# A change to a kernel

A Trainium2 kernel in raw Bass. Each change is traced through the code before it is run; then its result is given, and at the end why.

## The inputs

From the reference program:

~~~python
kernel_name = 'mk_adj_ffn_d1_adj_r2_6849b8'
~~~

The reference program's inputs, by name, type and shape:

~~~text
x: float32 [8, 1024, 128]
adj: int32 [1024, 1024]
L0_gnn_W: float32 [128, 128]
L0_gnn_a: float32 [256, 1]
L0_ffn_Wq_pk: float32 [128, 1024]
L0_ffn_pk_keys: float32 [2, 128, 8, 64]
L0_ffn_Wq: float32 [128, 1024]
L0_ffn_keys_table: float32 [131072, 128]
L0_ffn_values_table: float32 [131072, 128]
L0_ffn_Wo: float32 [1024, 128]
~~~

## The kernel

This version passes the check below. Parts that the changes do not touch are left out, as marked.

~~~python
from contextlib import ExitStack
import concourse.bass as bass
from concourse import mybir
ALU = mybir.AluOpType
ACT = mybir.ActivationFunctionType
F32 = mybir.dt.float32
BF16 = mybir.dt.bfloat16
I32 = mybir.dt.int32
U32 = mybir.dt.uint32
U8 = mybir.dt.uint8
AX_X = mybir.AxisListType.X
P = 128
BATCH = 8
N = 1024
TILES = N // P
HEADS = 8
DK = 64
TOPK = 16
NUM_KV = P * P
KV = 2 * P
KV_BYTES = 4 * KV
RING = 4
UNITS = TILES
PE_ROWS = 8
EPS = 1e-5
ALPHA = 0.2
EDGE = 256
LEAD = 2
SUMMED = UNITS - LEAD
FAR = (3, 7)
NEAR = (0, 4)
SETS = FAR + NEAR
NEAR_UNITS = 4
FAR_ROW = TOPK - 1
LOADED = 32
HIDDEN = 8
BIG = 1e30
TAKEN = -3e38
STAIRS = [(0, 1, 16), (1, 1, 8), (2, 2, 5), (4, 4, 3), (8, 8, 1)]
CAND = sum(i * j for _, i, j in STAIRS)
def gat_and_product_key_attention(nc, x, adj, W, WT, a, WqpkT, keysT, Wq, table, Wo, out):
    with ExitStack() as ctx:
        def sb(name, shape, dt=F32):
            return ctx.enter_context(nc.sbuf_tensor(name, shape, dt))
        def bank(name, shape):
            return ctx.enter_context(nc.psum_tensor(name, shape, F32))
        def sem(name):
            return ctx.enter_context(nc.semaphore(name))
        ident = sb("ident", [P, P])
        causal = sb("causal", [P, P])
        rank_u = sb("rank_u", [P, CAND], U32)
# ... lines 52 to 95 left out
        wgt = sb("wgt", [P, UNITS, TOPK])
        idx = sb("idx", [P, UNITS, TOPK], U32)
        ring = sb("ring", [P, RING, TOPK, KV])
        far = sb("far", [P, len(SETS), KV])
        far_at = sb("far_at", [P, len(SETS)], U32)
        far_row = sb("far_row", [1, len(SETS), P], U32)
        part = sb("part", [P, KV])
        kv = sb("kv", [P, TILES, KV])
        diag = sb("diag", [P, PE_ROWS, P])
# ... lines 105 to 172 left out
        wgt_ready = sem("wgt_ready")
        rows_summed = sem("rows_summed")
        diag_ready = sem("diag_ready")
        pw_mm = sem("pw_mm")
# ... lines 177 to 189 left out
        act_mark = sem("act_mark")
        dve_mark = sem("dve_mark")
        table_bytes = table.bitcast(U8).rearrange("r d -> (r d)")
        def gathered(n, t):
            return n * (TOPK - PE_ROWS - (t in SETS)) * 16 + (TOPK - PE_ROWS) * 16
        HALVES = [1 + (t >= 4) for t in range(TILES)]
        HALVES_ALL = sum(HALVES)
        def halves(n, t):
            return n * HALVES_ALL + sum(HALVES[:t])
# ... lines 199 to 204 left out
        def _(sp):
# ... lines 206 to 214 left out
            def stores(b):
                for t in range(TILES):
                    sp.wait_ge(y_added, b * HEADS * UNITS + (HEADS - 1) * UNITS + t + 1)
                    sp.sem_inc(sp_mark, 1)
                    src = acc[:, bass.ds(b % 2, 1), t * P:(t + 1) * P].rearrange("p o n -> p (o n)")
                    dst_ = out[bass.ds(b, 1), t * P:(t + 1) * P, :].rearrange("o p n -> (o p) n")
                    sp.dma_start(dst_, src).then_inc(out_dma, 16)
            def load(b):
                sp.wait_ge(g_xn, b * TILES)
                sp.sem_inc(sp_mark, 1)
                sp.dma_start(xin[:], x[bass.ds(b, 1)].rearrange("o (t p) d -> (o p) t d", p=P)) \
                    .then_inc(x_dma, 16)
            def far_begin(n, i):
                sp.wait_ge(idx_ready, n * UNITS + SETS[i] + 1)
                sp.sem_inc(sp_mark, 1)
                with nc.allow_non_contiguous_dma(reason="one table address of each token"):
                    sp.dma_start(far_row[0:1, i, :], far_at[:, i:i + 1]).then_inc(far_row_dma[i], 16)
            def far_fetch(n, i, stop=P):
                sp.wait_ge(far_row_dma[i], n * 16)
                sp.sem_inc(sp_mark, 1)
                if not (isinstance(n, int) and n == 1):
                    sp.wait_ge(rows_summed, (n - 1) * UNITS + SETS[i] + 1)
                    sp.sem_inc(sp_mark, 1)
                for q in range(0, stop, LOADED):
                    _, at = nc.values_load_multi_w_load_instructions(
                        far_row[0:1, i, q:q + LOADED], engines=[mybir.EngineType.SP],
                        min_val=0, max_val=(HEADS * NUM_KV - 1) * KV_BYTES,
                        skip_runtime_bounds_check_because="made of two positions below 128 and a head below 8")
                    for j in range(LOADED):
                        sp.dma_start(far[q + j:q + j + 1, i, :].bitcast(U8), table_bytes[bass.ds(at[j], KV_BYTES)]) \
                            .then_inc(far_dma[i], 16)
            last_set = len(FAR) - 1
            def far_sets(n, sets, final=False):
                for i in sets:
                    if i < last_set:
                        far_begin(n, i + 1)
                    elif not final:
                        far_begin(n + 1, 0)
                    far_fetch(n, i)
            def turn(b):
                far_sets((b + 1) * HEADS, range(0, last_set))
                stores(b)
                far_sets((b + 1) * HEADS, range(last_set, last_set + 1))
            load(1)
            far_begin(1, last_set + 1)
            far_fetch(1, last_set + 1)
            far_begin(1, 0)
            far_begin(1, last_set + 2)
            far_fetch(1, 0)
            far_begin(1, 1)
            far_fetch(1, last_set + 2, P - LOADED)
            far_begin(2, 0)
            far_fetch(1, 1)
            with sp.Fori(2, HEADS) as h:
                far_sets(h, range(len(FAR)))
            with sp.Fori(0, BATCH - 2) as b:
                load(b + 2)
                turn(b)
                with sp.Fori(1, HEADS) as h:
                    far_sets((b + 1) * HEADS + h, range(len(FAR)))
            turn(BATCH - 2)
            with sp.Fori(1, HEADS - 1) as h:
                far_sets((BATCH - 1) * HEADS + h, range(len(FAR)))
            far_sets(BATCH * HEADS - 1, range(len(FAR)), True)
            stores(BATCH - 1)
            sp.wait_ge(out_dma, BATCH * TILES * 16)
        @block.gpsimd
        def _(pool):
            nc.gpsimd.memset(ident[:], 0.0).then_inc(consts, 1)
            nc.gpsimd.memset(causal[:], 0.0).then_inc(consts, 1)
            nc.gpsimd.iota(rank_u[:], pattern=[[1, CAND]], base=0, channel_multiplier=0).then_inc(consts, 1)
            for h in range(HEADS):
                nc.gpsimd.memset(head_row[:, h:h + 1], float(h * NUM_KV)).then_inc(consts, 1)
            pool.wait_ge(consts, 3 + HEADS)
            nc.gpsimd.affine_select(out=ident[:], in_=ident[:], compare_op=ALU.not_equal, fill=1.0,
                                    base=0, pattern=[[-1, P]], channel_multiplier=1).then_inc(consts, 1)
            nc.gpsimd.affine_select(out=causal[:], in_=causal[:], compare_op=ALU.is_ge, fill=-BIG,
                                    base=0, pattern=[[-1, P]], channel_multiplier=1).then_inc(consts, 1)
            def gathers(t, first=False):
                for k in range(TOPK if first or t not in SETS else FAR_ROW):
                    pool.indirect_dma_start(
                        out=ring[:, t % RING, k, :], out_offset=None, in_=table,
                        in_offset=bass.IndirectOffsetOnAxis(ap=idx[:, t, k:k + 1], axis=0)) \
                        .then_inc(pe_rows_dma[t] if k < PE_ROWS else dve_rows_dma[t], 16)
            for t in range(UNITS):
                pool.wait_ge(idx_ready, t + 1)
                if t == 0:
                    pool.wait_ge(pk_mm, 4)
                if t >= RING:
                    pool.wait_ge(rows_summed, t - RING + 1)
                gathers(t, True)
            with pool.Fori(1, BATCH * HEADS) as n:
                for t in range(UNITS):
                    pool.wait_ge(idx_ready, n * UNITS + t + 1)
                    pool.wait_ge(rows_summed, n * UNITS + t - RING + 1)
                    pool.sem_inc(pool_mark, 1)
                    gathers(t)
        @block.scalar
        def _(act):
            def projection(bn):
                act.wait_ge(hvar, bn + 1)
                nc.scalar.activation(rstd[:], mv[:, :, 1], ACT.Sqrt).then_inc(hstd, 1)
                for c in range(2):
                    act.wait_ge(hn_tp, 2 * bn + c + 1)
                    nc.scalar.copy(hnT[:, c * 512:(c + 1) * 512], ps_p[:, c, :]).then_inc(hnT_copied, 1)
                for t in range(TILES):
                    act.wait_ge(wh_mm, TILES * bn + t + 1)
                    nc.scalar.copy(wh[:, t, :], ps_p[:, t % 2, 0:P + 1]).then_inc(wh_copied, 1)
                for c in range(2):
                    act.wait_ge(dst_mm, 2 * bn + c + 1)
                    nc.scalar.copy(dst[:, c * 512:(c + 1) * 512], ps_p[:, c, :]).then_inc(dst_copied, 1)
            def graph_exp(g):
                act.wait_ge(g_edge, (g + 1) * (1 + N // EDGE))
                nc.scalar.activation(hn[:], edge[:], ACT.Exp, bias=row[:, R_NM:R_NM + 1],
                                     accum_out=row[:, R_SUM:R_SUM + 1]).then_inc(g_exp, 1)
            def graph_copy(g):
                for c in range(2):
                    act.wait_ge(g_tp, 2 * g + c + 1)
                    nc.scalar.copy(hnT[:, c * 512:(c + 1) * 512], ps_p[:, c, :]).then_inc(g_tp_copied, 1)
            def graph_elu(g):
                act.wait_ge(g_neg, g + 1)
                nc.scalar.activation(hneg[:], hneg[:], ACT.Exp).then_inc(g_elu, 1)
            def graph_sqrt(g):
                act.wait_ge(g_var, g + 1)
                nc.scalar.activation(row[:, R_STD:R_STD + 1], row[:, R_STD:R_STD + 1], ACT.Sqrt).then_inc(g_std, 1)
            def graph_keep(bn, it, g):
                act.wait_ge(g_xnT, g + 1)
                act.sem_inc(act_mark, 1)
                nc.scalar.copy(xnT[:, bass.ds(bn % 2, 1), bass.ds(it * P, P)].rearrange("p o n -> p (o n)"),
                               ps_t[:, 1, :]).then_inc(g_xnT_copied, 1)
            def choose_begin(b, a_unit, t):
                if not isinstance(a_unit, int) or a_unit >= 2:
                    act.wait_ge(q_mm, a_unit - 1)
                act.wait_ge(g_xnT_copied, b * TILES + t + 1)
                act.sem_inc(act_mark, 1)
                nc.scalar.copy(xt[:, t % 2, :],
                               xnT[:, bass.ds(b % 2, 1), t * P:(t + 1) * P].rearrange("p o n -> p (o n)")) \
                    .then_inc(xt_copied, 1)
            def choose_query(a_unit, t):
                act.wait_ge(q_mm, a_unit + 1)
                nc.scalar.mul(qT[:, t * P:(t + 1) * P], ps_t[:, 2, :], float(P) ** -0.5).then_inc(q_copied, 1)
            def choose_softmax(a_unit):
                act.wait_ge(top_ready, a_unit + 1)
                nc.scalar.activation(ew[:], top[:], ACT.Exp, bias=ntop[:, 0:1],
                                     accum_out=ewsum[:, 0:1]).then_inc(exp_top, 1)
            def query_weights(h, heads_done):
                act.wait_ge(q_mm, heads_done * UNITS)
                act.sem_inc(act_mark, 1)
                nc.scalar.copy(wq_cur[:], wq[:, bass.ds(h, 1), :].rearrange("p o n -> p (o n)")) \
                    .then_inc(wq_copied, 1)
            def diagonals(n, t):
                act.wait_ge(pw_mm, n * UNITS + t)
                act.wait_ge(wgt_ready, n * UNITS + t + 1)
                for k in range(PE_ROWS):
                    nc.scalar.mul(diag[:, k, :], ident[:], wgt[:, t, k:k + 1]).then_inc(diag_ready, 1)
            def attend_begin(n, t):
                act.wait_ge(k_tp, n * UNITS + t + 1)
                nc.scalar.copy(kT[:, t * P:(t + 1) * P], ps_t[:, 0, :]).then_inc(k_copied, 1)
            def attend_exp(n, t):
                cols = (t + 1) * P
                act.wait_ge(max_ready, n * UNITS + t + 1)
                nc.scalar.activation(prob[:, 0:cols], ps_s[:, 0:cols], ACT.Exp, bias=nmax[:, 0:1],
                                     accum_out=psum_row[:, 0:1]).then_inc(p_exp, 1)
            def attend_turned(n, t):
                cols = (t + 1) * P
                for c in range(HALVES[t]):
                    m = min(512, cols - 512 * c)
                    act.wait_ge(p_tp, halves(n, t) + c + 1)
                    nc.scalar.copy(probT[:, c * 512:c * 512 + m], ps_p[:, c, 0:m]).then_inc(p_copied, 1)
            def attend_out(n, t):
                act.wait_ge(o_mm, n * UNITS + t + 1)
                nc.scalar.copy(oT[:], oT_ps).then_inc(o_copied, 1)
            def near_begin(n, i):
                act.wait_ge(idx_ready, n * UNITS + SETS[i] + 1)
                act.sem_inc(act_mark, 1)
                with nc.allow_non_contiguous_dma(reason="one table address of each token"):
                    act.dma_start(far_row[0:1, i, :], far_at[:, i:i + 1]).then_inc(far_row_dma[i], 16)
            def near_load(n, i, part):
                if part in (0, NEAR_UNITS - 1):
                    act.wait_ge(far_row_dma[i], n * 16)
                    act.sem_inc(act_mark, 1)
                    act.wait_ge(rows_summed, (n - 1) * UNITS + SETS[i] + 1)
                    act.sem_inc(act_mark, 1)
                q = part * LOADED
                _, at = nc.values_load_multi_w_load_instructions(
                    far_row[0:1, i, q:q + LOADED], engines=[mybir.EngineType.Activation],
                    min_val=0, max_val=(HEADS * NUM_KV - 1) * KV_BYTES,
                    skip_runtime_bounds_check_because="made of two positions below 128 and a head below 8")
                return at
            def near_rows(i, part, at, rows):
                for j in rows:
                    q = part * LOADED + j
                    act.dma_start(far[q:q + 1, i, :].bitcast(U8), table_bytes[bass.ds(at[j], KV_BYTES)]) \
                        .then_inc(far_dma[i], 16)
            act.wait_ge(aux_mm, 1)
            nc.scalar.copy(w_ext[:, P:P + 1], wh_ps[:, 0:1]).then_inc(aux_copied, 1)
            nc.scalar.copy(w_dst[:], wh_ps[:, 1:P + 1]).then_inc(aux_copied, 1)
            projection(0)
            for g in range(4):
                act.wait_ge(pk_mm, g + 1)
                nc.scalar.copy(pk[:].rearrange("p h s n -> p (h s n)")[:, g * 512:(g + 1) * 512],
                               ps_s[:, g % 2 * 512:(g % 2 + 1) * 512]).then_inc(pk_copied, 1)
            act.wait_ge(in_dma, 4 * 16)
            nc.scalar.copy(wq_cur[:], wq[:, 0, :]).then_inc(wq_copied, 1)
            graph_exp(0)
            graph_copy(0)
            for it in range(TILES):
                if it >= LEAD:
                    diagonals(0, it - LEAD)
                graph_elu(it)
                graph_sqrt(it)
                graph_keep(0, it, it)
                choose_begin(0, it, it)
                choose_query(it, it)
                if it < TILES - 1:
                    graph_exp(it + 1)
                    graph_copy(it + 1)
                choose_softmax(it)
            choose_begin(0, UNITS, 0)
            diagonals(0, SUMMED)
            query_weights(1, 1)
            def head(b, h, n, graph, ahead, first=False):
                if ahead and not first:
                    query_weights((h + 1) % HEADS, n + 1)
                for t in range(UNITS):
                    g = n + TILES
                    behind = (n, t - 1) if t else (n - 1, UNITS - 1)
                    if graph and t == 4:
                        graph_elu(g)
                    if graph and t == 5:
                        graph_sqrt(g)
                    if t or not first:
                        attend_exp(*behind)
                    if graph and t == 6:
                        graph_keep(b + 1, h, g)
                    if ahead and t in (1, 1 + NEAR_UNITS) and not first:
                        near_begin(n + 1, len(FAR) + t // NEAR_UNITS)
                    if ahead:
                        t1 = (t + 1) % UNITS
                        n1 = n + 1 + (t + 1) // UNITS
                        choose_begin(n1 // HEADS if graph else BATCH - 1, n1 * UNITS + t1, t1)
                    if t or not first:
                        attend_turned(*behind)
                    if ahead:
                        choose_softmax((n + 1) * UNITS + t)
                    attend_begin(n, t)
                    if t < UNITS - 1:
                        if not first or t + 1 > SUMMED:
                            diagonals(n, t + 1)
                    elif ahead:
                        diagonals(n + 1, 0)
                    fetch = not first and (ahead or t == 0)
                    if fetch:
                        near = len(FAR) + (t - 1) % UNITS // NEAR_UNITS
                        part = (t - 1) % NEAR_UNITS
                        at = near_load(n + 1 if t else n, near, part)
                        near_rows(near, part, at, range(0, HIDDEN))
                    if t or not first:
                        attend_out(*behind)
                    if ahead:
                        choose_query((n + 1) * UNITS + t, t)
                    if graph and t == 1:
                        graph_exp(g)
                    if graph and t == 2:
                        graph_copy(g)
                    if fetch:
                        near_rows(near, part, at, range(HIDDEN, LOADED))
                if not ahead:
                    attend_exp(n, UNITS - 1)
                    attend_turned(n, UNITS - 1)
                    attend_out(n, UNITS - 1)
            projection(1)
            head(0, 0, 0, True, True, True)
            with act.Fori(1, HEADS) as h:
                head(0, h, h, True, True)
            with act.Fori(1, BATCH - 1) as b:
                projection(b + 1)
                with act.Fori(0, HEADS) as h:
                    head(b, h, b * HEADS + h, True, True)
            last = BATCH - 1
            with act.Fori(0, HEADS - 1) as h:
                head(last, h, last * HEADS + h, False, True)
            head(last, HEADS - 1, BATCH * HEADS - 1, False, False)
        @block.tensor
        def _(pe):
            def projection(bn):
                if not isinstance(bn, int):
                    pe.wait_ge(p_copied, halves((bn - 1) * HEADS, 0) - HALVES[-1])
                elif bn:
                    pe.wait_ge(g_tp_copied, 2 * TILES)
                for c in range(2):
# ... lines 506 to 513 left out
                for t in range(TILES):
                    if t >= 2:
                        pe.wait_ge(wh_copied, TILES * bn + t - 1)
                    nc.tensor.matmul(ps_p[:, t % 2, 0:P + 1], hnT[:, t * P:(t + 1) * P], w_ext[:],
                                     start=True, stop=True).then_inc(wh_mm, 1)
                pe.wait_ge(wh_copied, TILES * (bn + 1))
                for c in range(2):
                    nc.tensor.matmul(ps_p[:, c, :], w_dst[:], hnT[:, c * 512:(c + 1) * 512],
                                     start=True, stop=True).then_inc(dst_mm, 1)
            def graph_transposes(g):
                pe.wait_ge(g_exp, g + 1)
                for c in range(2):
                    for j in range(4):
                        t = 4 * c + j
                        ins = nc.tensor.transpose(ps_p[:, c, j * P:(j + 1) * P], hn[:, t * P:(t + 1) * P], ident[:])
                    ins.then_inc(g_tp, 1)
            def graph_sum(bn, g, place):
                pe.wait_ge(wh_copied, TILES * (bn + 1))
                pe.wait_ge(g_neg, g)
                pe.wait_ge(g_tp_copied, 2 * g + 2)
                for j in range(TILES):
                    ins = nc.tensor.matmul(place[:, 0:P], hnT[:, j * P:(j + 1) * P], wh[:, j, 0:P],
                                           start=(j == 0), stop=(j == TILES - 1))
                ins.then_inc(g_mm, 1)
            def graph_turn(g, queries):
                pe.wait_ge(g_xn, g + 1)
                pe.wait_ge(g_xnT_copied, g)
                pe.wait_ge(q_copied, queries)
                nc.tensor.transpose(ps_t[:, 1, :], xn[:], ident[:]).then_inc(g_xnT, 1)
            def similarities(h, a_unit, t):
                pe.wait_ge(xt_copied, a_unit + 1)
                pe.wait_ge(sim_read, a_unit)
                if isinstance(a_unit, int) and a_unit == 0:
                    pe.wait_ge(pk_copied, 4)
                nc.tensor.matmul(ps_sim, xt[:, t % 2, :],
                                 pk[:, bass.ds(h, 1), :, :].rearrange("p o s n -> p (o s n)"),
                                 start=True, stop=True).then_inc(sim_mm, 1)
            def query(a_unit, t):
                pe.wait_ge(q_copied, a_unit)
                pe.wait_ge(wq_copied, heads_made[0])
                nc.tensor.matmul(ps_t[:, 2, :], wq_cur[:], xt[:, t % 2, :], start=True, stop=True) \
                    .then_inc(q_mm, 1)
            heads_made = [1]
            def weigh(n, t, graph):
                u = n * UNITS + t
                pe.wait_ge(pe_rows_dma[t], (n + 1) * PE_ROWS * 16)
                pe.wait_ge(diag_ready, (u + 1) * PE_ROWS)
                pe.wait_ge(rows_summed, u)
                if t == 4 and graph:
                    pe.wait_ge(g_neg, n + TILES + 1)
                for k in range(PE_ROWS):
                    ins = nc.tensor.matmul(pw_ps, diag[:, k, :], ring[:, t % RING, k, :],
                                           start=(k == 0), stop=(k == PE_ROWS - 1))
                ins.then_inc(pw_mm, 1)
            def turn_keys(n, t):
                u = n * UNITS + t
                pe.wait_ge(rows_summed, u + 1)
                pe.wait_ge(q_copied, min((n + 1) * UNITS + t, BATCH * HEADS * UNITS) if isinstance(n, int)
                           else (n + 1) * UNITS + t)
                if t == 6:
                    pe.wait_ge(g_xnT_copied, graph_rows[0])
                nc.tensor.transpose(ps_t[:, 0, :], kv[:, t, 0:P], ident[:]).then_inc(k_tp, 1)
            def scores(n, t):
                u = n * UNITS + t
                if isinstance(n, int) and u == 0:
                    pe.wait_ge(g_neg, TILES)
                pe.wait_ge(k_copied, u + 1)
# ... lines 581 to 583 left out
                for c in range(HALVES[t]):
                    m = min(512, cols - 512 * c)
                    nc.tensor.matmul(ps_s[:, c * 512:c * 512 + m], q, kT[:, c * 512:c * 512 + m],
                                     start=True, stop=(c < HALVES[t] - 1))
                nc.tensor.matmul(ps_s[:, t * P:cols], ident[:], causal[:], start=False, stop=True) \
                    .then_inc(s_mm, 1)
# ... lines 590 to 604 left out
            def attend_sum(n, t):
                u = n * UNITS + t
                pe.wait_ge(y_added, u)
                pe.wait_ge(p_copied, halves(n, t) + HALVES[t])
                for j in range(t + 1):
                    ins = nc.tensor.matmul(oT_ps, kv[:, j, P:KV], probT[:, j * P:(j + 1) * P],
                                           start=(j == 0), stop=(j == t))
                ins.then_inc(o_mm, 1)
            def attend_out(h, n, t):
                pe.wait_ge(o_copied, n * UNITS + t + 1)
                nc.tensor.matmul(y_ps, oT[:], wo[:, bass.ds(h, 1), :].rearrange("p o n -> p (o n)"),
                                 start=True, stop=True).then_inc(y_mm, 1)
            graph_rows = [None]
            pe.wait_ge(w_dma, 3 * 16)
            pe.wait_ge(a_ready, 2)
            nc.tensor.matmul(wh_ps, w_t[:], a_ext[:], start=True, stop=True).then_inc(aux_mm, 1)
            pe.wait_ge(consts, 5 + HEADS)
            projection(0)
# ... lines 623 to 634 left out
            for it in range(TILES):
# ... lines 636 to 640 left out
                if it < TILES - 1:
                    graph_transposes(it + 1)
                    graph_sum(0, it + 1, ps_s)
            pe.wait_ge(rows_summed, SUMMED)
            similarities(1, UNITS, 0)
            def head(b, h, n, graph, ahead, first=False):
                heads_made[0] = n + 2
                batch_made[0] = b + 2 if graph else BATCH
                graph_rows[0] = n + TILES + 1 if graph else BATCH * TILES
                for t in range(UNITS):
                    behind = (n, t - 1) if t else (n - 1, UNITS - 1)
                    if not first or t >= SUMMED:
                        weigh(n, t, graph)
                    if graph and t == 6:
                        graph_turn(n + TILES, (n + 1) * UNITS + t)
                    if t or not first:
                        attend_turn(*behind, graph)
                    if t == 0 and not first:
                        attend_sum(*behind)
                    turn_keys(n, t)
                    if graph and t == 3:
                        graph_sum(b + 1, n + TILES, wh_ps)
                    if ahead:
                        t1 = (t + 1) % UNITS
                        n1 = n + 1 + (t + 1) // UNITS
                        similarities(n1 % HEADS, n1 * UNITS + t1, t1)
                    if t:
                        attend_sum(*behind)
                    scores(n, t)
                    if ahead:
                        query((n + 1) * UNITS + t, t)
                    if graph and t == 2:
                        pe.wait_ge(p_copied, halves(n, 2))
                        graph_transposes(n + TILES)
                    if t:
                        attend_out(h, *behind)
                    elif not first:
                        attend_out((h + HEADS - 1) % HEADS, *behind)
                if not ahead:
                    attend_turn(n, UNITS - 1, graph)
                    attend_sum(n, UNITS - 1)
                    attend_out(h, n, UNITS - 1)
# ... lines 683 to 695 left out
        def _(dve):
            steps = [0]
            def step(ins):
                steps[0] += 1
                ins.then_inc(dve_step, 1)
                return steps[0]
            def after(count):
                dve.wait_ge(dve_step, count)
            def clear_steps():
                after(steps[0])
                dve.sem_clear(dve_step)
                steps[0] = 0
            def projection(bn):
# ... lines 709 to 714 left out
                after(c)
                nc.vector.tensor_scalar(mv[:, :, 1], mv[:, :, 1], EPS, None, ALU.add).then_inc(hvar, 1)
                dve.wait_ge(hstd, bn + 1)
                c = step(nc.vector.reciprocal(rstd[:], rstd[:]))
                after(c)
                dve.wait_ge(g_mm, TILES * bn)
                for t in range(TILES):
                    nc.vector.tensor_scalar(hn[:, t * P:(t + 1) * P], xin[:, t, :], mv[:, t, 0:1],
                                            rstd[:, t:t + 1], ALU.subtract, ALU.mult).then_inc(hn_ready, 1)
            def graph_edges(bn, it, g):
                src = wh[:, bass.ds(it, 1), P:P + 1].rearrange("p o n -> p (o n)")
# ... lines 726 to 741 left out
                for q in range(0, N, EDGE):
                    nc.vector.scalar_tensor_tensor(
                        out=edge[:, q:q + EDGE], in0=edge[:, q:q + EDGE], scalar=ALPHA, in1=edge[:, q:q + EDGE],
                        op0=ALU.mult, op1=ALU.max).then_inc(g_edge, 1)
            def graph_elu(it, g, place):
                dve.wait_ge(g_exp, g + 1)
                c = step(nc.vector.reciprocal(row[:, R_RECIP:R_RECIP + 1], row[:, R_SUM:R_SUM + 1]))
                after(c)
                dve.wait_ge(g_mm, g + 1)
                c = step(nc.vector.tensor_scalar(hp[:], place[:, 0:P], row[:, R_RECIP:R_RECIP + 1], None, ALU.mult))
                after(c)
                nc.vector.tensor_scalar(hneg[:], hp[:], 0.0, None, ALU.min).then_inc(g_neg, 1)
                xrow = xin[:, bass.ds(it, 1), :].rearrange("p o n -> p (o n)")
                c = step(nc.vector.scalar_tensor_tensor(out=x1[:], in0=hp[:], scalar=0.0, in1=xrow,
                                                        op0=ALU.max, op1=ALU.add))
                after(c)
            def graph_out(bn, it, g, first):
                dve.wait_ge(g_elu, g + 1)
                c = step(nc.vector.scalar_tensor_tensor(out=x1[:], in0=hneg[:], scalar=-1.0, in1=x1[:],
# ... lines 761 to 770 left out
                after(c)
                nc.vector.tensor_scalar(row[:, R_STD:R_STD + 1], gmv[:, 1:2], EPS, None, ALU.add).then_inc(g_var, 1)
            def graph_norm(g):
                dve.wait_ge(g_std, g + 1)
                c = step(nc.vector.reciprocal(row[:, R_RSTD:R_RSTD + 1], row[:, R_STD:R_STD + 1]))
                after(c)
                dve.wait_ge(g_xnT, g)
                nc.vector.tensor_scalar(xn[:], x1[:], gmv[:, 0:1], row[:, R_RSTD:R_RSTD + 1],
                                        ALU.subtract, ALU.mult).then_inc(g_xn, 1)
            row_sum = [0]
            def add_row(n, t, k):
                w = wgt[:, t, k:k + 1]
                rows = ring[:, t % RING, k, :]
                if k == FAR_ROW and t in SETS and not (isinstance(n, int) and n == 0):
                    rows = far[:, SETS.index(t), :]
                    dve.wait_ge(far_dma[SETS.index(t)], P * 16)
                    dve.sem_clear(far_dma[SETS.index(t)])
                if k == PE_ROWS:
                    row_sum[0] = step(nc.vector.tensor_scalar(ps_part, rows, w, None, ALU.mult))
                    return
                after(row_sum[0])
                row_sum[0] = step(nc.vector.scalar_tensor_tensor(
                    out=part[:] if k == TOPK - 1 else ps_part, in0=rows, scalar=w, in1=ps_part,
                    op0=ALU.mult, op1=ALU.add))
            def sum_rows(n, t):
                dve.wait_ge(pw_mm, n * UNITS + t + 1)
                if t == 0:
                    dve.wait_ge(o_mm, n * UNITS)
                after(row_sum[0])
                nc.vector.tensor_tensor(kv[:, t, :], part[:], pw_ps, ALU.add).then_inc(rows_summed, 1)
            def no_row(n, t, k):
                pass
            def choose_sets(h, t, a_unit):
                sim = [ps_sim[:, s * P:(s + 1) * P] for s in range(2)]
                dve.wait_ge(sim_mm, a_unit + 1)
                dve.sem_inc(dve_mark, 1)
                m = [step(nc.vector.max(side[:, s, 0, 0:8], sim[s])) for s in range(2)]
                for s in range(2):
                    after(m[s])
                    m[s] = step(nc.vector.match_replace(left[:, s, :], side[:, s, 0, 0:8], sim[s], TAKEN))
                for s in range(2):
                    step(nc.vector.max_index(sidx[:, s, 0:8], side[:, s, 0, 0:8], sim[s]))
                for s in range(2):
                    after(m[s])
                    m[s] = step(nc.vector.max(side[:, s, 0, 8:16], left[:, s, :]))
                for s in range(2):
                    after(m[s])
                    m[s] = step(nc.vector.max_index(sidx[:, s, 8:16], side[:, s, 0, 8:16], left[:, s, :]))
                after(m[0])
                hrow = head_row[:, bass.ds(h, 1)]
                c = step(nc.vector.tensor_scalar(side[:, 0, 1, :], sidx[:, 0, :], hrow, None, ALU.add))
                after(m[1])
                nc.vector.tensor_scalar(side[:, 1, 1, :], sidx[:, 1, :], float(P), None, ALU.mult) \
                    .then_inc(sim_read, 1)
                return c
            def choose_sums(n, t, a_unit, c, add):
                add(n, t, PE_ROWS)
                add(n, t, PE_ROWS + 1)
                dve.wait_ge(sim_read, a_unit + 1)
                after(c)
                at = 0
                for i0, ni, nj in STAIRS:
                    o = cand[:, :, at:at + ni * nj].rearrange("p c (i j) -> p c i j", j=nj)
                    s0 = side[:, 0, :, i0:i0 + ni].unsqueeze(3).broadcast_to([P, 2, ni, nj])
                    s1 = side[:, 1, :, 0:nj].unsqueeze(2).broadcast_to([P, 2, ni, nj])
                    c = step(nc.vector.tensor_tensor(o, s0, s1, ALU.add))
                    at += ni * nj
                add(n, t, PE_ROWS + 2)
                after(c)
                c = step(nc.vector.max(top[:, 0:8], cand[:, 0, :]))
                add(n, t, PE_ROWS + 3)
                after(c)
                c = step(nc.vector.match_replace(cleft[:], top[:, 0:8], cand[:, 0, :], TAKEN))
                step(nc.vector.max_index(pos[:, 0:8], top[:, 0:8], cand[:, 0, :]))
                add(n, t, PE_ROWS + 4)
                after(c)
                c = step(nc.vector.max(top[:, 8:16], cleft[:]))
                add(n, t, PE_ROWS + 5)
                after(c)
                nc.vector.tensor_scalar(ntop[:], top[:, 0:1], -1.0, None, ALU.mult).then_inc(top_ready, 1)
                c = step(nc.vector.max_index(pos[:, 8:16], top[:, 8:16], cleft[:]))
                add(n, t, PE_ROWS + 6)
                after(c)
                c = step(nc.vector.tensor_copy(posf[:], pos[:]))
                add(n, t, PE_ROWS + 7)
                return c
            def choose_rows(t, a_unit, c):
                after(c)
                for k in range(TOPK):
                    c = step(nc.vector.scalar_tensor_tensor(
                        out=hot[:, k, :], in0=rank[:], scalar=posf[:, k:k + 1], in1=cand[:, 1, :],
                        op0=ALU.is_equal, op1=ALU.mult, accum_out=idxf[:, k:k + 1]))
                after(c)
                if t in SETS:
                    i = SETS.index(t)
                    step(nc.vector.tensor_scalar(far_at[:, i:i + 1], idxf[:, FAR_ROW:FAR_ROW + 1], float(KV_BYTES), None,
                                                 ALU.mult))
                nc.vector.tensor_copy(idx[:, t, :], idxf[:]).then_inc(idx_ready, 1)
            def weights(t, a_unit):
                dve.wait_ge(exp_top, a_unit + 1)
                c = step(nc.vector.reciprocal(ewsum[:, 1:2], ewsum[:, 0:1]))
                after(c)
                nc.vector.tensor_scalar(wgt[:, t, :], ew[:], ewsum[:, 1:2], None, ALU.mult).then_inc(wgt_ready, 1)
            dve.wait_ge(consts, 5 + HEADS)
            step(nc.vector.tensor_copy(rank[:], rank_u[:]))
            step(nc.vector.memset(row[:], 0.0))
            dve.wait_ge(w_dma, 3 * 16)
            nc.vector.tensor_copy(a_ext[:, 0:1], a_sb[:, 0:1]).then_inc(a_ready, 1)
            nc.vector.tensor_copy(a_ext[:, 1:P + 1], a_sb[:, 1:2].broadcast_to([P, P])).then_inc(a_ready, 1)
            projection(0)
            dve.wait_ge(adj_dma, 16)
            for t in range(TILES):
                c = step(nc.vector.tensor_scalar(mask[:, t, :], mask[:, t, :].bitcast(I32), 0, -BIG,
                                                 ALU.is_le, ALU.mult))
            after(c)
            graph_edges(0, 0, 0)
            for it in range(TILES):
                graph_elu(it, it, ps_s)
                graph_out(0, it, it, True)
                graph_norm(it)
                if it < TILES - 1:
                    graph_edges(0, it + 1, it + 1)
                c = choose_sets(0, it, it)
                if it >= LEAD:
                    dve.wait_ge(dve_rows_dma[it - LEAD], (TOPK - PE_ROWS) * 16)
                    c = choose_sums(0, it - LEAD, it, c, add_row)
                    sum_rows(0, it - LEAD)
                else:
                    c = choose_sums(0, it, it, c, no_row)
                choose_rows(it, it, c)
                weights(it, it)
            clear_steps()
            def row_max(n, t):
                dve.wait_ge(s_mm, n * UNITS + t + 1)
                nc.vector.tensor_reduce(nmax[:], ps_s[:, 0:(t + 1) * P], AX_X, ALU.max, negate=True) \
                    .then_inc(max_ready, 1)
            def add_head(b, n, t):
                u = n * UNITS + t
                dve.wait_ge(p_exp, u + 1)
                c = step(nc.vector.reciprocal(rz[:], psum_row[:]))
                after(c)
                dve.wait_ge(y_mm, u + 1)
                place = acc[:, bass.ds(b % 2, 1), t * P:(t + 1) * P].rearrange("p o n -> p (o n)")
                nc.vector.scalar_tensor_tensor(out=place, in0=y_ps, scalar=rz[:, 0:1], in1=place,
                                               op0=ALU.mult, op1=ALU.add).then_inc(y_added, 1)
            def head(b, h, n, graph, ahead, first=False):
                for t in range(UNITS):
                    a_unit = (n + 1) * UNITS + t
                    if ahead:
                        c = choose_sets((h + 1) % HEADS, t, a_unit)
                    if t == 0 and not first:
                        weights(UNITS - 1, a_unit - 1)
                    if t and ahead:
                        weights(t - 1, a_unit - 1)
                    if t >= 2:
                        add_head(b, n, t - 2)
                    elif not first:
                        add_head((n - 1) // HEADS, n - 1, UNITS - 2 + t)
                    if t:
                        row_max(n, t - 1)
                    elif not first:
                        row_max(n - 1, UNITS - 1)
                    dve.wait_ge(dve_rows_dma[t], gathered(n, t))
                    if first and t < SUMMED:
                        c = choose_sums(n, t, a_unit, c, no_row)
                        choose_rows(t, a_unit, c)
                    elif ahead:
                        c = choose_sums(n, t, a_unit, c, add_row)
                        sum_rows(n, t)
                        choose_rows(t, a_unit, c)
                    else:
                        dve.wait_ge(sim_mm, BATCH * HEADS * UNITS + 1)
                        for k in range(PE_ROWS, TOPK):
                            add_row(n, t, k)
                        sum_rows(n, t)
                    if graph:
                        g = n + TILES
                        if t == 0:
                            graph_edges(b + 1, h, g)
                        if t == 3:
                            graph_elu(h, g, wh_ps)
                        if t == 4:
                            graph_out(b + 1, h, g, first)
                        if t == 5:
                            graph_norm(g)
                if not ahead:
                    add_head(b, n, UNITS - 2)
                    row_max(n, UNITS - 1)
                    add_head(b, n, UNITS - 1)
                clear_steps()
            projection(1)
            head(0, 0, 0, True, True, True)
            with dve.Fori(1, HEADS) as h:
                head(0, h, h, True, True)
            with dve.Fori(1, BATCH - 1) as b:
                projection(b + 1)
                clear_steps()
                with dve.Fori(0, HEADS) as h:
                    head(b, h, b * HEADS + h, True, True)
            last = BATCH - 1
            with dve.Fori(0, HEADS - 1) as h:
                head(last, h, last * HEADS + h, False, True)
            head(last, HEADS - 1, BATCH * HEADS - 1, False, False)
def kernel(x, adj, L0_gnn_W, L0_gnn_a, L0_ffn_Wq_pk, L0_ffn_pk_keys, L0_ffn_Wq, L0_ffn_keys_table,
# ... lines 975 to 979 left out
    W = f(L0_gnn_W)
# ... lines 981 to 990 left out
    for name, v in ins.items():
        v = np.ascontiguousarray(v)
        arrays[f"in_{name}"] = v
        args.append(nc.dram_tensor(f"in_{name}", v.shape, mybir.dt.from_np(v.dtype), kind="ExternalInput").ap())
    args.append(nc.dram_tensor("out_x", (BATCH, N, P), F32, kind="ExternalOutput").ap())
# ... lines 996 to 998 left out
~~~

## The check

Each version is built for the chip and then run in the instruction-level simulator with its race detector on. The run must end, and the outputs must be finite and agree with the reference within bounds. A version can fail by a data race, a semaphore race, a deadlock, NaN or inf, wrong values, a read of memory that it has not written, or a refusal by the build. The simulator fills memory that was never written with NaN and refuses most reads of bytes that still belong to an earlier tile.

## Change 1, to the kernel above

~~~diff
--- before.py
+++ after.py
@@ -27,10 +27,14 @@
 EDGE = 256
 LEAD = 2
 SUMMED = UNITS - LEAD
-FAR = (3, 7)
-NEAR = (0, 4)
-SETS = FAR + NEAR
-NEAR_UNITS = 4
+SETS = (1, 6, 0, 4, 3)
+SP_ORDER = (0, 4, 1)
+SP_STOP = {0: P, 4: 64, 1: P}
+SP_FIRST_ORDER = (2, 0, 4, 1)
+NEAR_BEGIN = {1: 2, 5: 3}
+NEAR_PARTS = {1: (2, 0, (20, 20)), 2: (2, 40, (20, 20)), 3: (2, 80, (24, 24)), 4: (4, 64, (32,)),
+              5: (3, 0, (20, 20)), 6: (3, 40, (20, 20)), 7: (3, 80, (24, 24)), 0: (4, 96, (32,))}
+FIRST_PARTS = (4, 5, 6, 7)
 FAR_ROW = TOPK - 1
 LOADED = 32
 HIDDEN = 8
@@ -229,13 +233,13 @@
                 sp.sem_inc(sp_mark, 1)
                 with nc.allow_non_contiguous_dma(reason="one table address of each token"):
                     sp.dma_start(far_row[0:1, i, :], far_at[:, i:i + 1]).then_inc(far_row_dma[i], 16)
-            def far_fetch(n, i, stop=P):
+            def far_fetch(n, i):
                 sp.wait_ge(far_row_dma[i], n * 16)
                 sp.sem_inc(sp_mark, 1)
                 if not (isinstance(n, int) and n == 1):
                     sp.wait_ge(rows_summed, (n - 1) * UNITS + SETS[i] + 1)
                     sp.sem_inc(sp_mark, 1)
-                for q in range(0, stop, LOADED):
+                for q in range(0, SP_STOP.get(i, P), LOADED):
                     _, at = nc.values_load_multi_w_load_instructions(
                         far_row[0:1, i, q:q + LOADED], engines=[mybir.EngineType.SP],
                         min_val=0, max_val=(HEADS * NUM_KV - 1) * KV_BYTES,
@@ -243,39 +247,33 @@
                     for j in range(LOADED):
                         sp.dma_start(far[q + j:q + j + 1, i, :].bitcast(U8), table_bytes[bass.ds(at[j], KV_BYTES)]) \
                             .then_inc(far_dma[i], 16)
-            last_set = len(FAR) - 1
-            def far_sets(n, sets, final=False):
-                for i in sets:
-                    if i < last_set:
-                        far_begin(n, i + 1)
-                    elif not final:
-                        far_begin(n + 1, 0)
+            def far_sets(n, order, follows):
+                for j, i in enumerate(order):
+                    if j + 1 < len(order):
+                        far_begin(n, order[j + 1])
+                    elif follows is not None:
+                        far_begin(n + 1, follows)
                     far_fetch(n, i)
             def turn(b):
-                far_sets((b + 1) * HEADS, range(0, last_set))
+                n = (b + 1) * HEADS
+                far_begin(n, SP_ORDER[1])
+                far_fetch(n, SP_ORDER[0])
                 stores(b)
-                far_sets((b + 1) * HEADS, range(last_set, last_set + 1))
+                far_sets(n, SP_ORDER[1:], SP_ORDER[0])
             load(1)
-            far_begin(1, last_set + 1)
-            far_fetch(1, last_set + 1)
-            far_begin(1, 0)
-            far_begin(1, last_set + 2)
-            far_fetch(1, 0)
-            far_begin(1, 1)
-            far_fetch(1, last_set + 2, P - LOADED)
-            far_begin(2, 0)
-            far_fetch(1, 1)
+            far_begin(1, SP_FIRST_ORDER[0])
+            far_sets(1, SP_FIRST_ORDER, SP_ORDER[0])
             with sp.Fori(2, HEADS) as h:
-                far_sets(h, range(len(FAR)))
+                far_sets(h, SP_ORDER, SP_ORDER[0])
             with sp.Fori(0, BATCH - 2) as b:
                 load(b + 2)
                 turn(b)
                 with sp.Fori(1, HEADS) as h:
-                    far_sets((b + 1) * HEADS + h, range(len(FAR)))
+                    far_sets((b + 1) * HEADS + h, SP_ORDER, SP_ORDER[0])
             turn(BATCH - 2)
             with sp.Fori(1, HEADS - 1) as h:
-                far_sets((BATCH - 1) * HEADS + h, range(len(FAR)))
-            far_sets(BATCH * HEADS - 1, range(len(FAR)), True)
+                far_sets((BATCH - 1) * HEADS + h, SP_ORDER, SP_ORDER[0])
+            far_sets(BATCH * HEADS - 1, SP_ORDER, None)
             stores(BATCH - 1)
             sp.wait_ge(out_dma, BATCH * TILES * 16)
         @block.gpsimd
@@ -362,11 +360,6 @@
                 act.sem_inc(act_mark, 1)
                 nc.scalar.copy(wq_cur[:], wq[:, bass.ds(h, 1), :].rearrange("p o n -> p (o n)")) \
                     .then_inc(wq_copied, 1)
-            def diagonals(n, t):
-                act.wait_ge(pw_mm, n * UNITS + t)
-                act.wait_ge(wgt_ready, n * UNITS + t + 1)
-                for k in range(PE_ROWS):
-                    nc.scalar.mul(diag[:, k, :], ident[:], wgt[:, t, k:k + 1]).then_inc(diag_ready, 1)
             def attend_begin(n, t):
                 act.wait_ge(k_tp, n * UNITS + t + 1)
                 nc.scalar.copy(kT[:, t * P:(t + 1) * P], ps_t[:, 0, :]).then_inc(k_copied, 1)
@@ -389,22 +382,21 @@
                 act.sem_inc(act_mark, 1)
                 with nc.allow_non_contiguous_dma(reason="one table address of each token"):
                     act.dma_start(far_row[0:1, i, :], far_at[:, i:i + 1]).then_inc(far_row_dma[i], 16)
-            def near_load(n, i, part):
-                if part in (0, NEAR_UNITS - 1):
+            def near_load(n, i, q, rows, waits):
+                if waits:
                     act.wait_ge(far_row_dma[i], n * 16)
                     act.sem_inc(act_mark, 1)
-                    act.wait_ge(rows_summed, (n - 1) * UNITS + SETS[i] + 1)
-                    act.sem_inc(act_mark, 1)
-                q = part * LOADED
+                    if not (isinstance(n, int) and n == 1):
+                        act.wait_ge(rows_summed, (n - 1) * UNITS + SETS[i] + 1)
+                        act.sem_inc(act_mark, 1)
                 _, at = nc.values_load_multi_w_load_instructions(
-                    far_row[0:1, i, q:q + LOADED], engines=[mybir.EngineType.Activation],
+                    far_row[0:1, i, q:q + rows], engines=[mybir.EngineType.Activation],
                     min_val=0, max_val=(HEADS * NUM_KV - 1) * KV_BYTES,
                     skip_runtime_bounds_check_because="made of two positions below 128 and a head below 8")
                 return at
-            def near_rows(i, part, at, rows):
-                for j in rows:
-                    q = part * LOADED + j
-                    act.dma_start(far[q:q + 1, i, :].bitcast(U8), table_bytes[bass.ds(at[j], KV_BYTES)]) \
+            def near_rows(i, q, at):
+                for j, offset in enumerate(at):
+                    act.dma_start(far[q + j:q + j + 1, i, :].bitcast(U8), table_bytes[bass.ds(offset, KV_BYTES)]) \
                         .then_inc(far_dma[i], 16)
             act.wait_ge(aux_mm, 1)
             nc.scalar.copy(w_ext[:, P:P + 1], wh_ps[:, 0:1]).then_inc(aux_copied, 1)
@@ -419,8 +411,6 @@
             graph_exp(0)
             graph_copy(0)
             for it in range(TILES):
-                if it >= LEAD:
-                    diagonals(0, it - LEAD)
                 graph_elu(it)
                 graph_sqrt(it)
                 graph_keep(0, it, it)
@@ -431,7 +421,6 @@
                     graph_copy(it + 1)
                 choose_softmax(it)
             choose_begin(0, UNITS, 0)
-            diagonals(0, SUMMED)
             query_weights(1, 1)
             def head(b, h, n, graph, ahead, first=False):
                 if ahead and not first:
@@ -447,8 +436,8 @@
                         attend_exp(*behind)
                     if graph and t == 6:
                         graph_keep(b + 1, h, g)
-                    if ahead and t in (1, 1 + NEAR_UNITS) and not first:
-                        near_begin(n + 1, len(FAR) + t // NEAR_UNITS)
+                    if ahead and t in NEAR_BEGIN and not (first and t not in FIRST_PARTS):
+                        near_begin(n + 1, NEAR_BEGIN[t])
                     if ahead:
                         t1 = (t + 1) % UNITS
                         n1 = n + 1 + (t + 1) // UNITS
@@ -458,17 +447,11 @@
                     if ahead:
                         choose_softmax((n + 1) * UNITS + t)
                     attend_begin(n, t)
-                    if t < UNITS - 1:
-                        if not first or t + 1 > SUMMED:
-                            diagonals(n, t + 1)
-                    elif ahead:
-                        diagonals(n + 1, 0)
-                    fetch = not first and (ahead or t == 0)
+                    fetch = t in FIRST_PARTS if first else ahead or t == 0
                     if fetch:
-                        near = len(FAR) + (t - 1) % UNITS // NEAR_UNITS
-                        part = (t - 1) % NEAR_UNITS
-                        at = near_load(n + 1 if t else n, near, part)
-                        near_rows(near, part, at, range(0, HIDDEN))
+                        near, start, loads = NEAR_PARTS[t]
+                        at = near_load(n + 1 if t else n, near, start, loads[0], True)
+                        near_rows(near, start, at[:HIDDEN])
                     if t or not first:
                         attend_out(*behind)
                     if ahead:
@@ -478,7 +461,11 @@
                     if graph and t == 2:
                         graph_copy(g)
                     if fetch:
-                        near_rows(near, part, at, range(HIDDEN, LOADED))
+                        near_rows(near, start + HIDDEN, at[HIDDEN:])
+                        start += loads[0]
+                        for rows in loads[1:]:
+                            near_rows(near, start, near_load(n + 1 if t else n, near, start, rows, False))
+                            start += rows
                 if not ahead:
                     attend_exp(n, UNITS - 1)
                     attend_turned(n, UNITS - 1)
@@ -557,7 +544,7 @@
             def weigh(n, t, graph):
                 u = n * UNITS + t
                 pe.wait_ge(pe_rows_dma[t], (n + 1) * PE_ROWS * 16)
-                pe.wait_ge(diag_ready, (u + 1) * PE_ROWS)
+                pe.wait_ge(diag_ready, u + 1)
                 pe.wait_ge(rows_summed, u)
                 if t == 4 and graph:
                     pe.wait_ge(g_neg, n + TILES + 1)
@@ -800,6 +787,12 @@
                 nc.vector.tensor_tensor(kv[:, t, :], part[:], pw_ps, ALU.add).then_inc(rows_summed, 1)
             def no_row(n, t, k):
                 pass
+            def diagonals(n, t):
+                dve.wait_ge(pw_mm, n * UNITS + t)
+                dve.wait_ge(wgt_ready, n * UNITS + t + 1)
+                nc.vector.tensor_tensor(diag[:], ident[:].unsqueeze(1).broadcast_to([P, PE_ROWS, P]),
+                                        wgt[:, t, 0:PE_ROWS].unsqueeze(2).broadcast_to([P, PE_ROWS, P]),
+                                        ALU.mult).then_inc(diag_ready, 1)
             def choose_sets(h, t, a_unit):
                 sim = [ps_sim[:, s * P:(s + 1) * P] for s in range(2)]
                 dve.wait_ge(sim_mm, a_unit + 1)
@@ -899,6 +892,8 @@
                     c = choose_sums(0, it, it, c, no_row)
                 choose_rows(it, it, c)
                 weights(it, it)
+                if it >= LEAD - 1:
+                    diagonals(0, it + 1 - LEAD)
             clear_steps()
             def row_max(n, t):
                 dve.wait_ge(s_mm, n * UNITS + t + 1)
@@ -937,12 +932,15 @@
                     elif ahead:
                         c = choose_sums(n, t, a_unit, c, add_row)
                         sum_rows(n, t)
+                        diagonals(n if t < UNITS - 1 else n + 1, (t + 1) % UNITS)
                         choose_rows(t, a_unit, c)
                     else:
                         dve.wait_ge(sim_mm, BATCH * HEADS * UNITS + 1)
                         for k in range(PE_ROWS, TOPK):
                             add_row(n, t, k)
                         sum_rows(n, t)
+                        if t < UNITS - 1:
+                            diagonals(n, t + 1)
                     if graph:
                         g = n + TILES
                         if t == 0:
~~~

### Trace

1. The hunks, in order:
- Constants: `SETS = (1, 6, 0, 4, 3)`. Index 0 is unit 1, 1 is unit 6, 2 is unit 0, 3 is unit 4, 4 is unit 3. `far`, `far_at`, `far_row` grow from 4 to 5 sets.
- SP `far_fetch`: its row count now comes from `SP_STOP` (set 4: 64 rows).
- SP `far_sets`, `turn`, prologue and loops: order (0, 4, 1), first trip (2, 0, 4, 1).
- ACT `diagonals` and its calls are removed.
- ACT `near_load`/`near_rows`: variable starts and counts. `NEAR_PARTS` gives set 2 at t=1..3, set 3 at t=5..7, set 4 rows 64..95 at t=4 and 96..127 at the next head's t=0.
- ACT `near_begin` runs at t=1 (set 2) and t=5 (set 3).
- PE `weigh`: waits `diag_ready` for u+1.
- DVE: new `diagonals` as one `tensor_tensor`, called in the prologue and in `head`.

2. Row coverage. `far_dma[i]` must reach `P * 16` = 2048 for each head. Sets 0 and 1: SP fetches 128 rows. Set 4: SP 64, ACT 32 + 32. Set 2: 40 + 40 + 48 = 128. Set 3: the same. For n=1, set 2 comes from SP in full, because `SP_STOP.get(2, P)` is 128; ACT in the first head runs only t in (4, 5, 6, 7), so set 2 is not fetched twice. Set 4's last 32 rows for n=1 come at head 1, t=0. Every sum is 128.

3. Can the clear of `far_dma[i]` meet the next head's increments? DVE clears in `add_row`, then `sum_rows` raises `rows_summed`. Both fetchers wait for `(n - 1) * UNITS + SETS[i] + 1` from n=2 on. For n=1 nothing has been cleared yet, and n=0 does not use `far`. The wait on `rows_summed` orders these.

4. `diag_ready` counts. Prologue: it=1 makes diagonals(0,0), it=7 makes diagonals(0,6), so 7 increments. `weigh(0,6)` needs 7. Head 0, t=6: `sum_rows(0,6)`, then diagonals(0,7) gives 8, as `weigh(0,7)` needs. At t=7, diagonals(1,0) waits `pw_mm >= 8`, already met by `sum_rows(0,7)`, and `wgt_ready >= 9`, raised by weights(0) at head 0, t=1. In the last head no diagonal is made after t=7, and none is needed. Overwriting `diag` follows the previous unit's `pw_mm`. Operands are fp32 in SBUF, with shape [P, 8, P] on all three; broadcast views are already used for `cand`. `ident` is ordered by DVE's wait on `consts`. This part holds.

5. Is `wgt[:, t]` still the right head's when it is read? diagonals(n, t+1) runs at head n, step t; weights for (n+1, t+1) is written at step t+2. The read comes first on the same queue, and DVE's wait on `pw_mm` in `sum_rows(n, t+1)`, at step t+1, covers it, as `weigh(n, t+1)` waits for that `diag_ready`.

6. `far_row[0, 4]` has two readers. ACT reads 96..127 for head n at head n, t=0. SP's `far_begin(n+1, 4)` waits for `idx_ready >= (n+1)*8 + 4`, raised at DVE head n, t=3, after weights of unit 2, which needs ACT's softmax of head n, t=2. That is later on ACT's queue than the load, so the overwrite is ordered.

7. Who starts set 4's address row, and when? `NEAR_BEGIN` holds only sets 2 and 3. Thus `far_row_dma[4]` is incremented only by SP's `far_begin(n, 4)`. ACT at head n, t=4 executes `near_load(n + 1, 4, 64, 32, True)`, whose first line is `act.wait_ge(far_row_dma[i], n * 16)`, here (n+1)*16. ACT now depends on SP progress within head n, t=4.

8. First trips. SP for n=1: begin 2, begin 0, fetch 2, begin 4, fetch 0, begin 1, fetch 4, begin(2,0), fetch 1. Begin 4 needs `idx_ready >= 12`, which is DVE head 0, t=3. ACT at head 0, t=4 waits for 16 and gets it. begin(2,0) needs 18, which is DVE head 1, t=1; units 0 and 1 of n=1 are already fetched. Head 1, t=0 on ACT supplies set 4's remainder before DVE's t=3. Middle trip, n=3: SP does begin(3,4), fetch(3,0), begin(3,1), fetch(3,4), begin(4,0), fetch(3,1), then next begin(4,4). That needs `idx_ready >= 36`, DVE head 3, t=3. ACT at head 3, t=4 waits for 64 and gets it.

9. The batch boundary. SP's `Fori(2, HEADS)` ends with far_sets(7), which leaves `far_row_dma[4]` at 7*16 = 112 and has begun (8,0). The next SP instructions are in `Fori(0, BATCH - 2)` with b=0: `load(b + 2)`, that is load(2), and only afterwards `turn(0)`, whose first line `far_begin(n, SP_ORDER[1])` is begin(8,4).
load(2) executes `sp.wait_ge(g_xn, b * TILES)` with 16. `g_xn` is raised once per `graph_norm`: 8 in the prologue, then one at t=5 in each head with `graph`. The 16th is head 7, t=5, g=15.
That `graph_norm(15)` on DVE begins with `dve.wait_ge(g_std, g + 1)`, 16. `g_std` comes from ACT's `graph_sqrt`, under `if graph and t == 5`. In head 7 that instruction is on ACT's queue after all of t=4.

10. Is ACT able to reach head 7, t=5? At head 7, t=4, `fetch` is true (`ahead` is True), and near_load(8, 4, 64, 32, True) waits for `far_row_dma[4] >= 8*16 = 128`. The value is 112. The missing 16 come from SP's begin(8,4), behind load(2). The chain closes: ACT waits for SP's begin(8,4); SP waits for `g_xn` 16; DVE waits for `g_std` 16; ACT's `graph_sqrt(15)` stands behind the blocked wait. No other printed increment of `far_row_dma[4]` exists, and the absolute targets n*16 leave no room for a clear. ScalarE's queue is strict FIFO by the Trainium skill's page on PSUM, and this is a wait on ACT's own stream, so the later activation cannot overtake it.

11. Was this cycle in the earlier code? There ACT issued both near begins itself, so ACT waited on no SP address row. SP's far sets were needed only by DVE at units 3 and 7 of the following head. The cycle is new with set 4 being split between the queues.

12. Remaining places. Near begin at t=5 waits for `idx_ready` (n+1)*8+5, DVE head n, t=4, whose needs are ACT's t ≤ 4 work; this is met. The near begin at t=1 needs DVE's t=0 only. In `turn`, stores(b) needs `y_added` up to DVE head n, t=1, reached with set 2 from ACT; begin(n,4) is ahead of stores. SBUF growth is 1 KiB in `far`, plus small rows; the total cannot be formed from the printed lines. The left-out parts of `attend_turn`, `graph_edges`, `graph_out`, `kernel`, `projection` and `scores` cannot raise `g_std` in place of `graph_sqrt` without breaking its count.

13. Weighing. Row coverage, clears, diagonals and `far_row` reuse are ordered on the printed lines. The cycle in steps 9 and 10 holds on every schedule, at head 7 of batch 0, and no data race or wrong value was found before it. The forecast is that the run stops in a deadlock, with ACT at `far_row_dma[4] >= 128`, SP at `g_xn >= 16` and DVE at `g_std >= 16`.

Verdict before the run: it deadlocks (chance of passing: 3 in 100).

### Result

The version deadlocked.

~~~text
DeadlockException: Deadlock detected!
simulate(): machine quiescent with 13 timeline(s) still parked — deadlock:
  Core 0: DVE waits for PE, PE waits for ACT, ACT waits for SP, SP waits for DVE.
  The program has branches, so an instruction said to be still to come may never run.
  Core 0: DVE is stuck at I-18387 (TensorScalarPtr, kernel.py:909): y_mm (Sem182) is 59 and must be >= 60. PE I-14399 (Matmult, kernel.py:602) adds 1 on each pass of its loop, and PE is stuck in that loop at I-14605; 32 more instructions would add to it.
  Core 0: PE is stuck at I-14605 (Matmult, kernel.py:602): o_copied (Sem181) is 59 and must be >= 60. ACT I-9574 (TensorCopy, kernel.py:379) adds 1 on each pass of its loop, and ACT is stuck in that loop at I-10147; 32 more instructions would add to it.
  Core 0: ACT is stuck at I-10147 (EventSemaphore, just before kernel.py:392): far_row_dma3 (Sem125) is 112 and must be >= 128. SP I-2493 (DMACopy, kernel.py:235) would add 16, but comes 5
~~~

## Trying a fix

Steps 9 and 10 found this cycle. ACT's 112 against 128 is its wait for begin(8, 4) at head 7, t=4; `far_row_dma3` is likely named after unit 3, set index 4. `o_copied` and `y_mm` at 59 are consequences. The message is cut after SP; `load(2)` should precede that begin.

~~~diff
--- before.py
+++ after.py
@@ -255,7 +255,9 @@
                         far_begin(n + 1, follows)
                     far_fetch(n, i)
-            def turn(b):
+            def turn(b, loads=True):
                 n = (b + 1) * HEADS
                 far_begin(n, SP_ORDER[1])
+                if loads:
+                    load(b + 2)
                 far_fetch(n, SP_ORDER[0])
                 stores(b)
@@ -267,9 +269,8 @@
                 far_sets(h, SP_ORDER, SP_ORDER[0])
             with sp.Fori(0, BATCH - 2) as b:
-                load(b + 2)
                 turn(b)
                 with sp.Fori(1, HEADS) as h:
                     far_sets((b + 1) * HEADS + h, SP_ORDER, SP_ORDER[0])
-            turn(BATCH - 2)
+            turn(BATCH - 2, False)
             with sp.Fori(1, HEADS - 1) as h:
                 far_sets((BATCH - 1) * HEADS + h, SP_ORDER, SP_ORDER[0])
~~~

begin(8, 4) now needs only `idx_ready` 68, raised in DVE's head 7, t=3, so ACT can pass t=4 and reach `graph_sqrt(15)`, which releases `load(2)`. The later fetch of set 0 serves head 8, t=1, and the stores need no set 4 rows. Counts, load guards and space stay as they were. The last turn still loads nothing. A second fault in later batches or in left-out lines remains possible, but the printed waits favour a pass. Chance of passing: 82 in 100.

The patched version passed the check.

The run confirms in the simulator that the cycle is gone; it was not run on a chip. The patch cures it: begin(n, 4) now precedes `load(b + 2)`, and nothing of the change is given up. What the name `far_row_dma3` stands for was a guess, as the line that creates the semaphore is left out; that the message names an SP DMA as the missing increment fits set index 4, whose address row only SP begins.

## Why change 1 failed

A wait on one queue for a DMA of another must not stand ahead of work that the issuing queue needs first. Before the change ACT began both near sets itself for n of 2 and up. For n=1 SP did, behind `load(1)`, whose `g_xn` 8 comes from the prologue. The cycle is in the program's own waits, so by the code a chip would hang too (not run).

The trace in hindsight. Steps 9 and 10 decided it: SP's `load(2)` ahead of begin(8,4).
Step 10, "DVE waits for `g_std` 16", and step 13, "DVE at `g_std >= 16`", are false. DVE stops earlier in t=5, in `add_head(b, n, t - 2)`, at `y_mm >= 60`.
Step 11, "ACT waited on no SP address row", is false. For n=1 SP began sets 2 and 3, and ACT waited on set 3's row at head 1, t=0, with part 3.
Step 12 made a claim about left-out lines raising `g_std`; nothing printed tests it.
SP's own wait is not in the printed message, so `g_xn` 16 rests on the code. The pass of the patched version settles, for the simulator, the doubts on diagonals, row counts and clears.

To carry over. When a queue newly waits for a DMA that another queue issues, list every wait ahead of that issue on the issuing queue, inside loops and across their boundaries, and check that none needs, directly or through other queues, work behind the new wait.
